# A change to a kernel

A Trainium2 kernel in raw Bass for eight cores. Each change is traced through the code before it is run; then its result is given, and at the end why.

## The inputs

From the reference program:

~~~python
kernel_name = 'mk_seq_postln_d1_jaxref_1024_821260'
def setup_inputs(seed: int = 0):
    np.random.seed(seed)
    _w = jnp.asarray
    def _L0_attn_setup():
        import jax, jax.numpy as jnp
        import numpy as np
        from math import sqrt
        DIM, RANK, NHEADS = (1024, 64, 16)
        B, T = (2, 2048)
        key = jax.random.key(seed)
        kx, kq, kk, kv = jax.random.split(key, 4)
        QK_a = sqrt(6.0 / (RANK + DIM))
        VO_a = sqrt(6.0 / (NHEADS * DIM + DIM))
        x = jax.random.normal(kx, (B, T, DIM), dtype=jnp.float32)
        Q = jax.random.uniform(kq, (NHEADS, RANK, DIM), jnp.float32, -QK_a, QK_a)
        K = jax.random.uniform(kk, (NHEADS, RANK, DIM), jnp.float32, -QK_a, QK_a)
        VO = jax.random.uniform(kv, (NHEADS, DIM, DIM), jnp.float32, -VO_a, VO_a)
        return {'x': x, 'Q': Q, 'K': K, 'VO': VO}
    _L0_attn_in = _L0_attn_setup()
    def _L0_ffn_setup():
        import jax, jax.numpy as jnp
        import numpy as np
        D_MODEL, D_FF, RANK = (1024, 4096, 256)
        B, S = (4, 4096)
        key = jax.random.key(seed)
        ks = jax.random.split(key, 7)
        return {'x': jax.random.normal(ks[0], (B, S, D_MODEL), dtype=jnp.float32), 'U1': jax.random.normal(ks[1], (D_MODEL, RANK), dtype=jnp.float32) * 0.02, 'V1': jax.random.normal(ks[2], (RANK, D_FF), dtype=jnp.float32) * 0.02, 'b1': jnp.zeros((D_FF,), dtype=jnp.float32), 'U2': jax.random.normal(ks[3], (D_FF, RANK), dtype=jnp.float32) * 0.02, 'V2': jax.random.normal(ks[4], (RANK, D_MODEL), dtype=jnp.float32) * 0.02, 'b2': jnp.zeros((D_MODEL,), dtype=jnp.float32)}
    _L0_ffn_in = _L0_ffn_setup()
    _d = {
        "L0_attn_x": _L0_attn_in["x"],
        "L0_attn_Q": _L0_attn_in["Q"],
        "L0_attn_K": _L0_attn_in["K"],
        "L0_attn_VO": _L0_attn_in["VO"],
        "L0_ffn_U1": _L0_ffn_in["U1"],
        "L0_ffn_V1": _L0_ffn_in["V1"],
        "L0_ffn_b1": _L0_ffn_in["b1"],
        "L0_ffn_U2": _L0_ffn_in["U2"],
        "L0_ffn_V2": _L0_ffn_in["V2"],
        "L0_ffn_b2": _L0_ffn_in["b2"],
    }
    _x0 = _d["L0_attn_x"]
    _d["L0_attn_x"] = jax.random.normal(jax.random.fold_in(jax.random.key(seed), 1), (4, 4096, 1024), dtype=_x0.dtype)
    del _x0
    return _d
~~~

## The kernel

This version passes the check below. Parts that the changes do not touch are left out, as marked.

~~~python
import contextlib
import numpy as np
import concourse.bass as bass
import concourse.mybir as mybir
from concourse.bass_utils import run_bass_kernel_spmd
F32 = mybir.dt.float32
BF = mybir.dt.bfloat16
ACT = mybir.ActivationFunctionType
ALU = mybir.AluOpType
D = 1024
T = 4096
TQ = 2048
NH = 16
R = 64
NB = 4
TB = 512
NTT = TB // 128
NUC = T // 128
NDC = D // 128
DFF = 4096
RK = 256
NFT = DFF // 128
EPS = 1e-5
QK_SCALE = 1.0 / 32.0
NM = NB * NH
NQ = 8 * NM
LEAD = 12
NST = 16
def build_nc():
    nc = bass.Bass("TRN2", target_bir_lowering=False)
    x = nc.dram_tensor("x", [T, D], F32, kind="ExternalInput").ap()
    q_in = nc.dram_tensor("q", [NH, R, D], F32, kind="ExternalInput").ap()
    k_in = nc.dram_tensor("k", [NH, R, D], F32, kind="ExternalInput").ap()
    vo_in = nc.dram_tensor("vo", [NH, D, D], F32, kind="ExternalInput").ap()
    u1_in = nc.dram_tensor("u1", [D, RK], F32, kind="ExternalInput").ap()
    v1_in = nc.dram_tensor("v1", [RK, DFF], F32, kind="ExternalInput").ap()
    b1_in = nc.dram_tensor("b1", [DFF], F32, kind="ExternalInput").ap()
    u2_in = nc.dram_tensor("u2", [DFF, RK], F32, kind="ExternalInput").ap()
    v2_in = nc.dram_tensor("v2", [RK, D], F32, kind="ExternalInput").ap()
    b2_in = nc.dram_tensor("b2", [D], F32, kind="ExternalInput").ap()
    xk_d = nc.dram_tensor("xk_d", [NH // 2, 2, 128, T // 2], BF, kind="Internal").ap()
    xq_d = nc.dram_tensor("xq_d", [NH // 2, 128, TQ], BF, kind="Internal").ap()
    et_d = nc.dram_tensor("et_d", [2, NTT, 128, T // 2], BF, kind="Internal").ap()
    h1_d = nc.dram_tensor("h1_d", [TQ, D], F32, kind="Internal").ap()
    hb_d = nc.dram_tensor("hb_d", [TQ, D], BF, kind="Internal").ap()
    y = nc.dram_tensor("y", [TQ, D], F32, kind="ExternalOutput").ap()
    sem = nc.alloc_semaphore
    with contextlib.ExitStack() as stA:
        x_tok = stA.enter_context(nc.sbuf_tensor("x_tok", [128, NUC * D], BF))
        order = [("k", 0)] + [("x", j) for j in range(4)] + [("k", 1)]
        for pr in range(8):
            order += [("K", 0, pr)]
            order += [("k", pr + 2)] if pr < 6 else []
            order += [("x", pr)] if pr >= 4 else []
        for pr in range(8):
            order += [("K", 1, pr)]
            order += [("q", (pr - 1) // 2)] if pr in (1, 3, 5) else []
        for pr in range(8):
            order += [("Q", 0, pr), ("Q", 1, pr)]
            order += [("q", pr + 3)] if pr < 5 else []
            order += [("x", 8 + pr - 4)] if pr >= 4 else []
        for pr in range(8):
            order += [("K", 2, pr), ("x", 12 + pr), ("Q", 2, pr)]
        rest = [("K", i, pr) for pr in range(1, 8) for i in range(3, 8)]
        rest += [("Q", 3, pr) for pr in range(8)]
        fill = [("K", 3, 0), ("K", 4, 0)] + rest[:2]
        order += [fill[0], ("x", 20), ("x", 21), fill[1], ("x", 22), ("x", 23),
                  fill[2], ("x", 24), ("x", 25), ("K", 5, 0), ("x", 26), ("x", 27),
                  fill[3], ("x", 28), ("x", 29), ("K", 6, 0), ("x", 30), ("x", 31)]
        rest = rest[2:]
        order += [rest[0], rest[5], ("K", 7, 0)]
        rest = rest[1:5] + rest[6:]
        n_early = len([t for t in order if t[0] in "KQ"])
        late = []
        for j, t in enumerate(rest):
            if j >= 5 and (j - 5) % 3 == 0 and (j - 5) // 3 < LEAD:
                late.append(("B", (j - 5) // 3))
            late.append(t)
        order = order + late
        tile_no = {t: n for n, t in enumerate(t for t in order if t[0] in "kqx")}
        proj_no = {t: n for n, t in enumerate(t for t in order if t[0] in "KQ")}
        NPJ = len(proj_no)
        NSL = 8
        NXT = 5
        def stored(e, n):
            if n < n_early:
                e.wait_ge(s_sl[n % NSL], 16 * (n // NSL + 1))
            else:
                first = n_early + (n % NSL - n_early) % NSL
                e.wait_ge(s_sw[n % NSL], 16 * ((n - first) // NSL + 1))
        def evicted(e, n):
            if n < n_early:
                e.wait_ge(s_pje, n + 1)
            else:
                e.wait_ge(s_pjl, n - n_early + 1)
        def store(e, t):
            n, (kind, i, pr) = proj_no[t], t
            evicted(e, n)
            if kind == "K":
                dst = xk_d[pr, i // 4, :, (i % 4) * 512:(i % 4 + 1) * 512]
            else:
                dst = xq_d[pr, :, i * 512:(i + 1) * 512]
            return dst
        def last_use(i):
            return max(n for t, n in proj_no.items() if t[1] == i)
        s_one = sem("s_one")
        s_idn = sem("s_idn")
        s_kld = [sem(f"s_kld{i}") for i in range(8)]
        s_qld = [sem(f"s_qld{i}") for i in range(4)]
        s_xld = [sem(f"s_xld{i}") for i in range(8)]
        s_xl1 = [sem(f"s_xl1{i}") for i in range(8)]
        s_tp = sem("s_tp")
        s_tpe = sem("s_tpe")
        s_pj = sem("s_pj")
        s_pje = sem("s_pje")
        s_pjl = sem("s_pjl")
        s_sl = [sem(f"s_sl{i}") for i in range(NSL)]
        s_sw = [sem(f"s_sw{i}") for i in range(NSL)]
        s_hld = [sem("s_hld0"), sem("s_hld1")]
        s_sc = sem("s_sc")
        s_mx = sem("s_mx")
        s_nM = sem("s_nM")
        s_f = sem("s_f")
        s_ex = sem("s_ex")
        s_rs = sem("s_rs")
        s_Z = sem("s_Z")
        s_rz = sem("s_rz")
        s_tb = [sem("s_tb0"), sem("s_tb1")]
        s_ts = [sem("s_ts0"), sem("s_ts1")]
        s_sh = [[sem(f"s_sh{k}{tt}") for tt in range(NTT)] for k in range(2)]
        s_hrw = [sem(f"s_hrw{b}") for b in range(3)]
        s_htp = sem("s_htp")
        s_hte = sem("s_hte")
        s_attg = sem("s_attg")
        s_pTe = sem("s_pTe")
        s_vod = [sem("s_vod0"), sem("s_vod1")]
        s_vol = [sem("s_vol0"), sem("s_vol1")]
        s_vog = sem("s_vog")
        s_voe = sem("s_voe")
        s_xa = [sem(f"s_xa{tt}") for tt in range(NTT)]
        s_cst = sem("s_cst")
        s_bn1 = sem("s_bn1")
        s_ag1 = sem("s_ag1")
        s_eps1 = sem("s_eps1")
        s_rs1 = sem("s_rs1")
        s_h1 = sem("s_h1")
        s_h1b = sem("s_h1b")
        s_h1st = sem("s_h1st")
        s_hbst = [sem("s_hbst0"), sem("s_hbst1")]
        s_w = [sem(n) for n in ("s_wU1", "s_wV1a", "s_wV1b", "s_wU2a", "s_wU2b", "s_wU2c",
                                 "s_wU2d", "s_wV2")]
        s_b1 = sem("s_b1")
# ... lines 153 to 170 left out
        with contextlib.ExitStack() as stH:
            sb = lambda name, shape, dt: stH.enter_context(nc.sbuf_tensor(name, shape, dt))
            ET = [sb("ET0", [128, NUC * TB], BF), sb("ET1", [128, NUC * TB], BF)]
            Es = [sb("Es0", [128, T // 2], BF), sb("Es1", [128, T // 2], BF)]
            Et = [sb("Et0", [128, T // 2], BF), sb("Et1", [128, T // 2], BF)]
            xkh = [sb("xkh0", [128, T // 2], BF), sb("xkh1", [128, T // 2], BF)]
            xqh = [sb("xqh0", [128, TB], BF), sb("xqh1", [128, TB], BF)]
            vo_t = sb("vo_sb", [128, 2 * NDC * 512], BF)
            vo_sb = vo_t.ap()
            pT = [sb("pT0", [128, NDC * TB], BF), sb("pT1", [128, NDC * TB], BF)]
            att = sb("att", [128, NTT * D], F32)
            nm = [sb("nm0", [128, NST], F32), sb("nm1", [128, NST], F32)]
            nM = sb("nM", [128, NST], F32)
            f0 = sb("f0", [128, NST], F32)
            z = [sb("z0", [128, NST], F32), sb("z1", [128, NST], F32)]
            Z = sb("Z", [128, NST], F32)
            rz = sb("rz", [128, NST], F32)
            h1b = [sb("h1b0", [128, D], BF), sb("h1b1", [128, D], BF)]
            b1sb = sb("b1sb", [128, NFT], F32)
            bst = sb("bst", [128, 24], F32)
            mv = sb("mv", [128, 8], F32)
            rstd = sb("rstd", [128, 4], F32)
            negh = sb("negh", [128, 1], F32)
            nmr = sb("nmr", [128, 4], F32)
            U2sb = [Es[0], Es[1], Et[0], Et[1]]
            U1sb, V2sb = xkh[0], xkh[1]
            vo_last = ET[0].ap()[:, 0:8192]
            hT = [ET[0].ap()[:, 8192:12288], ET[1].ap()[:, 0:4096],
                  ET[1].ap()[:, 4096:8192], ET[1].ap()[:, 8192:12288]]
            V1a = ET[0].ap()[:, 12288:16384]
            V1b = x_tok.ap()[:, 0:4096]
            h1row = [vo_sb[:, 0:4096], vo_sb[:, 4096:8192], pT[0].ap()[:, :],
                     ET[1].ap()[:, 12288:16384]]
            h1b3 = h1row[3]
            hres = [x_tok.ap()[:, 4096:4096 + 8192].bitcast(F32),
                    x_tok.ap()[:, 12288:12288 + 8192].bitcast(F32)]
            b2row = x_tok.ap()[:, 20480:20480 + 2048].bitcast(F32)
            NHC = 6
            Hc = [x_tok.ap()[:, 22528 + 512 * i:22528 + 512 * (i + 1)] for i in range(NHC)]
            p1 = [x_tok.ap()[:, 25600 + 1024 * i:25600 + 1024 * (i + 1)] for i in range(2)]
            q2 = [x_tok.ap()[:, 27648 + 1024 * i:27648 + 1024 * (i + 1)] for i in range(2)]
            def vo_step(m, s):
                return (0, 1, 0, 1, 2, 3, 2, 3)[s], (0, 0, 1, 1, 1, 1, 0, 0)[s] ^ (m % 2)
            idn = sb("idn", [128, 128], BF)
            wst = [ET[0].ap()[:, 0:8192], ET[0].ap()[:, 8192:16384]]
            xT = [ET[1].ap()[:, i * 4096:(i + 1) * 4096] for i in range(4)]
            xT.append(att.ap()[:, 0:2048].bitcast(BF))
            slot = [att.ap()[:, 2048 + 256 * i:2048 + 256 * (i + 1)].bitcast(BF)
                    for i in range(NSL)]
            def wT(kind, pr):
                if kind == "K":
                    return vo_sb[:, pr * D:(pr + 1) * D]
                return pT[pr // 4].ap()[:, (pr % 4) * D:(pr % 4 + 1) * D]
            def res(b, tt):
                if b == 3:
                    return att.ap()[:, tt * D:(tt + 1) * D]
                return hres[b % 2][:, tt * D:(tt + 1) * D]
            def pv_no(kind, b, i):
                if kind == "u1":
                    return (0, 2, 8, 18)[b] + i
                if kind == "t3":
                    return 4 + i
                return (10, 20, 28, 36)[b] + i
            ps_sc = stH.enter_context(nc.psum_tensor("ps_sc", [128, 2048], F32))
            pa = [stH.enter_context(nc.psum_tensor(f"pa{i}", [128, 512], F32))
                  for i in range(2)]
            pv = [stH.enter_context(nc.psum_tensor(f"pv{i}", [128, 512], F32))
                  for i in range(2)]
            pst = [ps_sc.ap()[:, i * 512:(i + 1) * 512].bitcast(BF) for i in range(4)]
            pp = [pa[0], pa[1], pv[0], pv[1]]
            def st(t, n):
                return t.ap()[:, n % NST:n % NST + 1]
            def tiles_of(w):
                return w.rearrange("p (dc t) -> p dc t", dc=NDC)
            def key_chunk(JJ):
                half, J = JJ // 16, JJ % 16
                return 16 * (J // 8) + 8 * half + J % 8
            def et_chunk(hd, JJ):
                return ET[hd % 2].ap().rearrange("p (ti J q) -> p ti J q", J=NUC, q=32)[
                    :, :, JJ, :]
            def ln1_normalise(e, b, tt):
                k = 4 * b + tt
                e.wait_ge(s_rs1, k + 1)
                a = att.ap()[:, tt * D:(tt + 1) * D]
                e.tensor_scalar(a, a, mv.ap()[:, 2 * tt:2 * tt + 1], rstd.ap()[:, tt:tt + 1],
                                ALU.subtract, ALU.mult).then_inc(s_h1, 1)
                e.wait_ge(s_h1, k + 1)
# ... lines 258 to 264 left out
            def tensor_a(e):
                def burst(q):
                    hd, tt, half = q // 8, (q % 8) // 2, q % 2
                    if q % 8 == 0:
                        e.wait_ge(s_hld[hd % 2], 64 * (hd // 2 + 1))
                    if q >= 1:
                        e.wait_ge(s_ex, q)
                    else:
                        e.wait_ge(s_tpe, len(tile_no))
                    for c in range(2):
                        for hf in range(2):
                            r0 = 64 * hf
                            mm = e.matmul(
                                ps_sc.ap()[:, hf * 1024 + c * 512:hf * 1024 + c * 512 + 512],
                                xqh[hd % 2].ap()[r0:r0 + 64, tt * 128:(tt + 1) * 128],
                                xkh[hd % 2].ap()[r0:r0 + 64,
                                                 half * 1024 + c * 512:
                                                 half * 1024 + c * 512 + 512],
                                start=True, stop=True)
                            if c == 1:
                                mm.then_inc(s_sc, 1)
                def att_group(m, s):
# ... lines 287 to 290 left out
                                e.wait_ge(s_sh[half][tt], 64 * (m + 1))
                    if gi >= 2:
                        e.wait_ge(s_pTe, gi - 1)
                    else:
                        evicted(e, NPJ - 4 + gi)
                    for JJ in range(NUC):
                        x0 = key_chunk(JJ) * D + s * 128
                        mm = e.matmul(pa[gi % 2].ap()[:, 0:512].rearrange(
                                          "p (ti q) -> p ti q", q=32),
                                      x_tok.ap()[:, x0:x0 + 128], et_chunk(m, JJ),
                                      start=(JJ == 0), stop=(JJ == NUC - 1))
                        if JJ == NUC - 1:
                            mm.then_inc(s_attg, 1)
                def vo_group(m, s):
                    vi = 8 * m + s
                    tt, eh = vo_step(m, s)
                    w = vo_sb if m < NM - 1 else vo_last
                    if s == 0:
                        e.wait_ge(s_pTe, 8 * (m + 1))
                    if s in (0, 2):
                        if m < NM - 1:
                            e.wait_ge(s_vod[eh], 16 * (m + 1))
                        else:
                            e.wait_ge(s_vol[eh], 16)
                    if vi >= 2:
                        e.wait_ge(s_voe, vi - 1)
                    else:
                        evicted(e, NPJ - 2 + vi)
                    for dc in range(NDC):
                        v0 = (eh * NDC + dc) * 512
                        mm = e.matmul(pv[vi % 2].ap()[:, 0:512],
                                      pT[m % 2].ap()[:, dc * 512 + tt * 128:
                                                     dc * 512 + (tt + 1) * 128],
                                      w[:, v0:v0 + 512],
                                      start=(dc == 0), stop=(dc == NDC - 1))
                        if dc == NDC - 1:
                            mm.then_inc(s_vog, 1)
                def transpose_tile(t):
                    n, kind, i = tile_no[t], t[0], t[1]
                    if kind == "x":
                        if i < 8:
                            e.wait_ge(s_xl1[i], 16)
                        else:
                            e.wait_ge(s_xld[i // 4], 16)
                        src, col = x_tok.ap(), i * D
                    else:
                        if kind == "k":
                            e.wait_ge(s_kld[i], 16)
                        else:
                            e.wait_ge(s_qld[i // 2], 16)
                        src, col = wst[0 if kind == "k" else 1], i * D
                    if n >= 4:
                        e.wait_ge(s_tpe, n - 3)
                    for dc in range(NDC):
                        tp = e.transpose(pst[n % 4][:, dc * 128:(dc + 1) * 128],
                                         src[:, col + dc * 128:col + (dc + 1) * 128],
                                         idn.ap()[:, :])
                        if dc == NDC - 1:
                            tp.then_inc(s_tp, 1)
                def project(t):
                    n, (kind, i, pr) = proj_no[t], t
                    e.wait_ge(s_tpe, max(tile_no["x", 4 * i + 3], tile_no[kind.lower(), pr]) + 1)
                    if n >= 4:
                        evicted(e, n - 4)
                    for dc in range(NDC):
                        mm = e.matmul(pp[n % 4].ap()[:, 0:512],
                                      wT(kind, pr)[:, dc * 128:(dc + 1) * 128],
                                      xT[i % NXT][:, dc * 512:(dc + 1) * 512],
                                      start=(dc == 0), stop=(dc == NDC - 1))
                        if dc == NDC - 1:
                            mm.then_inc(s_pj, 1)
                def h1_tile(k):
                    b, tt = k // 4, k % 4
                    if tt == 0:
                        e.wait_ge(s_hrw[b], 16)
                    if k >= 4:
                        e.wait_ge(s_hte, k - 3)
                    else:
                        e.wait_ge(s_ex, NQ)
                    for dc in range(NDC):
                        tp = e.transpose(pst[k % 4][:, dc * 128:(dc + 1) * 128],
                                         h1row[b][:, tt * D + dc * 128:tt * D + dc * 128 + 128],
                                         idn.ap()[:, :])
                        if dc == NDC - 1:
                            tp.then_inc(s_htp, 1)
                e.wait_ge(s_idn, 1)
                for t in order:
                    if t[0] in "kqx":
                        transpose_tile(t)
# ... lines 380 to 396 left out
            def tensor_ffn(e):
                def bank(n):
                    if n >= 2:
                        e.wait_ge(s_pve, n - 1)
                    else:
                        e.wait_ge(s_voe, 8 * NM - 1 + n)
                    return pv[n % 2].ap()[:, 0:512]
                def u1(b, rt):
                    if rt == 0:
# ... lines 406 to 451 left out
                def v2(b, i):
                    tt, dh = i // 2, i % 2
                    if i == 0:
                        e.wait_ge(s_q2e, 2 * (b + 1))
                        e.wait_ge(s_w[7], 16)
                    o = bank(pv_no("v2", b, i))
                    for r2 in range(2):
                        mm = e.matmul(o, q2[b % 2][:, r2 * 512 + tt * 128:r2 * 512 + tt * 128 + 128],
                                      V2sb.ap()[:, r2 * D + dh * 512:r2 * D + dh * 512 + 512],
                                      start=(r2 == 0), stop=(r2 == 1))
                        if r2 == 1:
                            mm.then_inc(s_pvg, 1)
                def h1_tile3(tt):
                    n = pv_no("t3", 3, tt)
                    e.wait_ge(s_h1b, 4 * (NB - 1) + tt + 1)
                    o = bank(n).bitcast(BF)
                    for dc in range(NDC):
                        tp = e.transpose(o[:, dc * 128:(dc + 1) * 128],
                                         h1b3[:, tt * D + dc * 128:tt * D + dc * 128 + 128],
                                         idn.ap()[:, :])
                        if dc == NDC - 1:
                            tp.then_inc(s_pvg, 1)
# ... lines 474 to 490 left out
            def scalar_a(e):
# ... lines 492 to 504 left out
                def store_blocks(n, half):
                    e.wait_ge(s_tb[half], n + 1)
                    if n >= NTT:
                        e.wait_ge(s_sh[half][n % NTT], 64 * (n // NTT))
                    e.dma_start(et_d[half, n % NTT], Et[half].ap()[:, :]).then_inc(s_ts[half], 16)
                def projected(t):
                    n = proj_no[t]
                    e.wait_ge(s_pj, n + 1)
                    stored(e, n - NSL)
                    e.activation(slot[n % NSL], pp[n % 4].ap()[:, 0:512], ACT.Copy,
                                 scale=QK_SCALE if t[0] == "K" else 1.0).then_inc(s_pjl, 1)
                def exponential(q):
# ... lines 517 to 522 left out
                    else:
# ... lines 524 to 526 left out
                        bias = st(nM, n)
                    e.activation(Es[half].ap()[:, :], ps_sc.ap()[:, :], ACT.Exp, bias=bias,
                                 accum_out=st(z[half], n)).then_inc(s_ex, 1)
                    if half == 1:
# ... lines 531 to 535 left out
                for t in order:
                    if t[0] in "KQ" and proj_no[t] >= n_early:
                        projected(t)
                    elif t[0] == "B":
# ... lines 540 to 577 left out
            def vector_a(e):
                def ln1_stats(b, s):
                    tt, eh = vo_step(NH * (b + 1) - 1, s)
                    b0 = 12 * (tt % 2)
                    e.wait_ge(s_voe, 8 * (NH * (b + 1) - 1) + s + 1)
                    e.bn_stats(bst.ap()[:, b0 + 6 * eh:b0 + 6 * eh + 6],
                               att.ap()[:, tt * D + eh * 512:tt * D + eh * 512 + 512]
                               ).then_inc(s_bn1, 1)
                    if s in (2, 3, 6, 7):
                        e.wait_ge(s_bn1, 8 * b + s + 1)
                        e.bn_aggr(mv.ap()[:, 2 * tt:2 * tt + 2], bst.ap()[:, b0:b0 + 12]
                                  ).then_inc(s_ag1, 1)
                def ln1_norm(b, tt):
                    ln1_normalise(e, b, tt)
                def norm(n):
                    e.wait_ge(s_ex, 2 * n + 2)
                    e.scalar_tensor_tensor(st(Z, n), st(z[0], n), st(f0, n), st(z[1], n),
                                           ALU.mult, ALU.add).then_inc(s_Z, 1)
                    e.wait_ge(s_Z, n + 1)
                    e.reciprocal(st(rz, n), st(Z, n)).then_inc(s_rz, 1)
                def transpose_half(n, half):
                    if n >= 1:
                        e.wait_ge(s_ts[half], 16 * n)
                    e.transpose(
                        Et[half].ap().rearrange("p (j J q) -> p j J q", j=4, q=32),
                        Es[half].ap().rearrange("p (J j k) -> p j J k", j=4, k=32)
                    ).then_inc(s_tb[half], 1)
                def burst(q):
                    n, half = q // 2, q % 2
                    e.wait_ge(s_sc, 2 * (q + 1))
                    e.tensor_reduce(st(nm[half], n), ps_sc.ap()[:, :],
                                    axis=mybir.AxisListType.X, op=ALU.max, negate=True
                                    ).then_inc(s_mx, 1)
                    if half == 0:
                        if n >= 1:
                            norm(n - 1)
                            transpose_half(n - 1, 1)
                    else:
                        e.wait_ge(s_mx, q + 1)
                        e.tensor_tensor(st(nM, n), st(nm[0], n), st(nm[1], n), ALU.min
                                        ).then_inc(s_nM, 1)
                        e.wait_ge(s_f, n + 1)
                        e.tensor_scalar(Es[0].ap()[:, :], Es[0].ap()[:, :], st(f0, n), None,
                                        ALU.mult).then_inc(s_rs, 1)
                        e.wait_ge(s_rs, n + 1)
                        transpose_half(n, 0)
                        if q == NQ - 1:
                            norm(n)
                            transpose_half(n, 1)
                def projected(t):
                    n = proj_no[t]
                    e.wait_ge(s_pj, n + 1)
                    if n >= NSL:
                        stored(e, n - NSL)
                    if t[0] == "K":
                        e.tensor_scalar_mul(slot[n % NSL], pp[n % 4].ap()[:, 0:512], QK_SCALE
                                            ).then_inc(s_pje, 1)
                    else:
                        e.tensor_copy(slot[n % NSL], pp[n % 4].ap()[:, 0:512]
                                      ).then_inc(s_pje, 1)
                for t in order:
                    if t[0] in "KQ" and proj_no[t] < n_early:
                        projected(t)
                    elif t[0] == "B":
                        burst(t[1])
                for m in range(NM + 1):
                    for s in range(8):
                        if m < NM:
                            gi = 8 * m + s
                            e.wait_ge(s_attg, gi + 1)
                            if m >= 2 and s == 0:
                                e.wait_ge(s_vog, 8 * (m - 1))
                            e.tensor_copy(pT[m % 2].ap()[:, s * 512:(s + 1) * 512],
                                          pa[gi % 2].ap()[:, 0:512]).then_inc(s_pTe, 1)
                        if m >= 1:
                            hv = m - 1
                            vi = 8 * hv + s
                            tt, eh = vo_step(hv, s)
                            b, h = hv // NH, hv % NH
                            if h == 0 and b > 0 and s == 0:
                                ln1_norm(b - 1, 3)
                            e.wait_ge(s_vog, vi + 1)
                            if s == 0:
                                e.wait_ge(s_rz, 4 * (hv + 1))
                            a = att.ap()[:, tt * 1024 + eh * 512:tt * 1024 + eh * 512 + 512]
                            r = st(rz, 4 * hv + tt)
                            if h == 0:
                                e.wait_ge(s_xa[tt], 16 * (b + 1))
                            else:
                                e.wait_ge(s_voe, 8 * (hv - 1) + (s ^ 2) + 1)
                            e.scalar_tensor_tensor(a, pv[vi % 2].ap()[:, 0:512], r, a,
                                                   ALU.mult, ALU.add).then_inc(s_voe, 1)
                            if h == NH - 1:
                                ln1_stats(b, s)
                                if b < NB - 1 and s in (3, 4, 7):
                                    ln1_norm(b, (3, 4, 7).index(s))
                        q = 8 * m + s + LEAD
                        if q < NQ:
                            burst(q)
                vector_ffn(e)
            def vector_ffn(e):
                def u1_evict(b):
                    if b >= 2:
                        e.wait_ge(s_hm, NFT * (b - 1))
                    for rt in range(2):
                        n = pv_no("u1", b, rt)
                        e.wait_ge(s_pvg, n + 1)
                        e.tensor_copy(p1[b % 2][:, rt * 512:(rt + 1) * 512],
                                      pv[n % 2].ap()[:, 0:512]).then_inc(s_pve, 1)
                def q2_evict(b):
                    e.wait_ge(s_u2, 2 * NFT * (b + 1))
                    if b >= 2:
                        e.wait_ge(s_pvg, pv_no("v2", b - 2, 7) + 1)
                    for r2 in range(2):
                        e.tensor_copy(q2[b % 2][:, r2 * 512:(r2 + 1) * 512],
                                      pa[r2].ap()[:, 0:512]).then_inc(s_q2e, 1)
                def norm2(b, tt):
                    k = 4 * b + tt
                    e.wait_ge(s_rs2, k + 1)
                    r = res(b, tt)
                    e.tensor_scalar(r, r, mv.ap()[:, 2 * tt:2 * tt + 1], rstd.ap()[:, tt:tt + 1],
                                    ALU.subtract, ALU.mult).then_inc(s_o, 1)
# ... lines 700 to 717 left out
                                norm2(b, tt - 1)
                    if b < NB - 1:
                        norm2(b, 3)
                u1_evict(0)
                for tt in range(NTT):
                    ln1_normalise(e, NB - 1, tt)
                for b in range(NB):
                    if b >= 1:
                        q2_evict(b - 1)
                    if b < NB - 1:
                        u1_evict(b + 1)
                    if b == 0:
                        for tt in range(NTT):
                            n = pv_no("t3", 3, tt)
                            e.wait_ge(s_pvg, n + 1)
                            e.tensor_copy(tiles_of(hT[3])[:, :, tt * 128:(tt + 1) * 128],
                                          tiles_of(pv[n % 2].ap()[:, 0:512].bitcast(BF))
                                          ).then_inc(s_pve, 1)
                    if b >= 1:
                        v2_evict(b - 1)
                q2_evict(NB - 1)
                v2_evict(NB - 1)
            def sync_a(e):
                def load_head(hd):
                    b, h = hd // NH, hd % NH
                    pr, hh = h // 2, h % 2
                    if hd >= 2:
                        e.wait_ge(s_sc, 16 * (hd - 1))
                    if hd == 0:
                        for t in [("K", i, 0) for i in range(8)] + [("Q", 0, 0)]:
                            stored(e, proj_no[t])
                    if hd == 2:
                        for n in range(NPJ - NSL, NPJ):
                            stored(e, n)
                    for hf in range(2):
                        e.dma_start(xkh[hd % 2].ap()[hf * 64:hf * 64 + 64, :],
                                    xk_d[pr, hf, hh * 64:hh * 64 + 64, :]
                                    ).then_inc(s_hld[hd % 2], 16)
                        e.dma_start(xqh[hd % 2].ap()[hf * 64:hf * 64 + 64, :],
                                    xq_d[pr, hh * 64:hh * 64 + 64, b * 512:(b + 1) * 512]
                                    ).then_inc(s_hld[hd % 2], 16)
                for t, n in proj_no.items():
                    if n < n_early:
                        e.dma_start(store(e, t), slot[n % NSL]).then_inc(s_sl[n % NSL], 16)
                load_head(0)
                load_head(1)
                for hd in range(NM):
                    for tt in range(NTT):
                        n = 4 * hd + tt
                        if tt == 0 and hd >= 2:
                            e.wait_ge(s_attg, 8 * (hd - 1))
                        if n == 0:
                            e.wait_ge(s_tp, max(tile_no.values()) + 1)
                        if n == 4:
                            e.wait_ge(s_pj, NPJ)
                        for half in range(2):
                            e.wait_ge(s_ts[half], 16 * (n + 1))
                            rows = et_d[half, tt].rearrange("(i k) (j f) -> j k i f", i=4, j=4)
                            for j in range(4):
                                e.dma_start(
                                    ET[hd % 2].ap()[32 * j:32 * (j + 1), :].rearrange(
                                        "p (ti h f) -> p ti h f", ti=16, h=2)[
                                        :, 4 * tt:4 * tt + 4, half, :],
                                    rows[j]).then_inc(s_sh[half][tt], 16)
                        if n == 4:
                            load_head(2)
                    if hd == 1:
                        for tt in range(NTT):
                            e.dma_start(att.ap()[:, tt * D:(tt + 1) * D],
                                        x[tt * 128:(tt + 1) * 128, :]).then_inc(s_xa[tt], 16)
                    if 0 < hd < NM - 2:
                        load_head(hd + 2)
                e.wait_ge(s_vog, 8 * (NM - 1))
                for b in range(NB - 1):
                    for k in range(2):
                        e.wait_ge(s_hbst[k], 32 * (b + 1))
                    e.dma_start(h1row[b].rearrange("p (tt d) -> p tt d", tt=NTT),
                                hb_d[b * 512:(b + 1) * 512, :].rearrange("(tt p) d -> p tt d", p=128)
                                ).then_inc(s_hrw[b], 16)
                e.wait_ge(s_attg, 8 * NM)
                def load_res(b):
                    e.dma_start(hres[b % 2].rearrange("p (tt d) -> p tt d", tt=NTT),
                                h1_d[b * 512:(b + 1) * 512, :].rearrange("(tt p) d -> p tt d", p=128)
                                ).then_inc(s_hrl[b % 2], 16)
# ... lines 802 to 814 left out
                        e.wait_ge(s_y[0], 64)
                        load_res(2)
                for b in range(NB):
                    e.wait_ge(s_y[b], 64)
            def gpsimd_a(e):
                def root1(b, tt):
                    k = 4 * b + tt
                    e.wait_ge(s_ag1, k + 1)
                    r = rstd.ap()[:, tt:tt + 1]
                    e.tensor_scalar(r, mv.ap()[:, 2 * tt + 1:2 * tt + 2], EPS, None, ALU.add
                                    ).then_inc(s_eps1, 1)
                    e.wait_ge(s_eps1, k + 1)
                    e.tensor_tensor(r, r, negh.ap()[:, :], ALU.pow).then_inc(s_rs1, 1)
                def root2(b, tt):
                    k = 4 * b + tt
                    e.wait_ge(s_ag2, k + 1)
                    r = rstd.ap()[:, tt:tt + 1]
                    e.tensor_scalar(r, mv.ap()[:, 2 * tt + 1:2 * tt + 2], EPS, None, ALU.add
                                    ).then_inc(s_eps2, 1)
                    e.wait_ge(s_eps2, k + 1)
                    e.tensor_tensor(r, r, negh.ap()[:, :], ALU.pow).then_inc(s_rs2, 1)
                    if b == NB - 1:
                        e.wait_ge(s_rs2, k + 1)
                        c = nmr.ap()[:, tt:tt + 1]
                        e.tensor_tensor(c, mv.ap()[:, 2 * tt:2 * tt + 1], r, ALU.mult
                                        ).then_inc(s_mr, 1)
                        e.wait_ge(s_mr, tt + 1)
                        e.tensor_scalar(c, c, -1.0, None, ALU.mult).then_inc(s_nmr, 1)
                def add_b2(b):
                    if b < NB - 1:
                        e.wait_ge(s_hrl[b % 2], 16 * (b // 2 + 1))
                    for tt in range(NTT):
                        if b == NB - 1:
                            e.wait_ge(s_h1b, 4 * b + tt + 1)
                        e.tensor_tensor(res(b, tt), res(b, tt), b2row, ALU.add
                                        ).then_inc(s_hres, 1)
                def load_x(i):
                    e.dma_start(x_tok.ap()[:, i * 4096:(i + 1) * 4096].rearrange(
                        "p (uc d) -> p uc d", uc=4),
                        x[i * 512:(i + 1) * 512, :].rearrange("(uc p) d -> p uc d", p=128)
                    ).then_inc(s_xld[i], 16)
                def load_x1(i):
                    e.dma_start(x_tok.ap()[:, i * D:(i + 1) * D], x[i * 128:(i + 1) * 128, :]
                                ).then_inc(s_xl1[i], 16)
                def load_k1(i):
                    e.dma_start(wst[0][:, i * D:(i + 1) * D],
                                k_in.rearrange("h r d -> (h r) d")[i * 128:(i + 1) * 128, :]
                                ).then_inc(s_kld[i], 16)
                def load_w(k, src_t, i, done):
                    e.dma_start(wst[k][:, i * 2 * D:(i + 1) * 2 * D].rearrange(
                        "p (pr d) -> p pr d", pr=2),
                        src_t.rearrange("h r d -> (h r) d")[i * 256:(i + 1) * 256, :].rearrange(
                            "(pr p) d -> p pr d", p=128)).then_inc(done[i], 16)
                load_k1(0)
                e.memset(idn.ap()[:, :], 1.0).then_inc(s_one, 1)
                e.wait_ge(s_one, 1)
                e.affine_select(idn.ap()[:, :], idn.ap()[:, :], [[1, 128]], ALU.is_equal, 0.0,
                                base=0, channel_multiplier=-1).then_inc(s_idn, 1)
                for i in range(4):
                    load_x1(i)
                for i in range(1, 8):
                    load_k1(i)
                for i in range(4, 8):
                    load_x1(i)
                for i in range(4):
                    load_w(1, q_in, i, s_qld)
                for i in range(2, 8):
                    load_x(i)
                e.memset(negh.ap()[:, :], -0.5).then_inc(s_cst, 1)
                e.wait_ge(s_cst, 1)
                for t, n in proj_no.items():
                    if n >= n_early:
                        e.dma_start(store(e, t), slot[n % NSL]).then_inc(s_sw[n % NSL], 16)
                e.wait_ge(s_pj, NPJ)
                e.wait_ge(s_attg, 3)
                e.dma_start(b1sb.ap(), b1_in.rearrange("(ft p) -> p ft", p=128),
                            allow_slow_non_contiguous=True).then_inc(s_b1, 16)
                def load_vo(m, eh, w, done):
                    e.dma_start(
                        w[:, eh * 4096:(eh + 1) * 4096].rearrange("p (dc e) -> p dc e", dc=NDC),
                        vo_in[m % NH, :, eh * 512:(eh + 1) * 512].rearrange(
                            "(dc p) e -> p dc e", p=128)).then_inc(done[eh], 16)
                load_vo(0, 0, vo_sb, s_vod)
                load_vo(0, 1, vo_sb, s_vod)
                for m in range(1, NM - 1):
                    b = m // NH - 1
                    ln = m >= NH and m % NH == 0
                    if ln:
                        root1(b, 0)
                        root1(b, 1)
                    e.wait_ge(s_vog, 8 * (m - 1) + 6)
                    load_vo(m, m % 2, vo_sb, s_vod)
                    if ln:
                        root1(b, 2)
                    e.wait_ge(s_vog, 8 * (m - 1) + 8)
                    load_vo(m, 1 - m % 2, vo_sb, s_vod)
                    if ln:
                        root1(b, 3)
                e.wait_ge(s_sc, 2 * NQ)
                e.dma_start(U1sb.ap().rearrange("p (dc r) -> p dc r", dc=NDC),
                            u1_in.rearrange("(dc p) r -> p dc r", p=128)).then_inc(s_w[0], 16)
                e.dma_start(V2sb.ap().rearrange("p (rc d) -> p rc d", rc=2),
                            v2_in.rearrange("(rc p) d -> p rc d", p=128)).then_inc(s_w[7], 16)
                for k in range(4):
                    if k < 2:
# ... lines 920 to 950 left out
            with nc.Block() as blk:
# ... lines 952 to 955 left out
                blk.gpsimd(gpsimd_a)
    return nc
_cache = {}
def kernel(L0_attn_x, L0_attn_Q, L0_attn_K, L0_attn_VO,
           L0_ffn_U1, L0_ffn_V1, L0_ffn_b1, L0_ffn_U2, L0_ffn_V2, L0_ffn_b2):
    xs = np.ascontiguousarray(np.asarray(L0_attn_x, dtype=np.float32))
    Q = np.ascontiguousarray(np.asarray(L0_attn_Q, dtype=np.float32))
    K = np.ascontiguousarray(np.asarray(L0_attn_K, dtype=np.float32))
    VO = np.ascontiguousarray(np.asarray(L0_attn_VO, dtype=np.float32))
# ... lines 965 to 984 left out
    for c in range(8):
        bidx, off = c // 2, (c % 2) * TQ
        out[bidx, off:off + TQ] = res.results[c]["y"]
    return out
~~~

## The check

Each version is built for the chip and then run in the instruction-level simulator with its race detector on. The run must end, and the outputs must be finite and agree with the reference within bounds. A version can fail by a data race, a semaphore race, a deadlock, NaN or inf, wrong values, a read of memory that it has not written, or a refusal by the build. The simulator fills memory that was never written with NaN and refuses most reads of bytes that still belong to an earlier tile.

## Change 1, to the kernel above

~~~diff
--- before.py
+++ after.py
@@ -77,6 +77,9 @@
                 late.append(("B", (j - 5) // 3))
             late.append(t)
         order = order + late
+        raw = [("k", 0)] + [("x", j) for j in range(4)] + [("k", j) for j in range(1, 8)]
+        raw += [("x", j) for j in range(4, 8)]
+        cast_behind = {r: max(r - 6, 0) if r < 12 else r - 7 for r in range(16)}
         tile_no = {t: n for n, t in enumerate(t for t in order if t[0] in "kqx")}
         proj_no = {t: n for n, t in enumerate(t for t in order if t[0] in "KQ")}
         NPJ = len(proj_no)
@@ -105,10 +108,10 @@
             return max(n for t, n in proj_no.items() if t[1] == i)
         s_one = sem("s_one")
         s_idn = sem("s_idn")
-        s_kld = [sem(f"s_kld{i}") for i in range(8)]
+        s_raw = [sem(f"s_raw{i}") for i in range(6)]
+        s_cast = sem("s_cast")
         s_qld = [sem(f"s_qld{i}") for i in range(4)]
         s_xld = [sem(f"s_xld{i}") for i in range(8)]
-        s_xl1 = [sem(f"s_xl1{i}") for i in range(8)]
         s_tp = sem("s_tp")
         s_tpe = sem("s_tpe")
         s_pj = sem("s_pj")
@@ -213,6 +216,10 @@
                 return (0, 1, 0, 1, 2, 3, 2, 3)[s], (0, 0, 1, 1, 1, 1, 0, 0)[s] ^ (m % 2)
             idn = sb("idn", [128, 128], BF)
             wst = [ET[0].ap()[:, 0:8192], ET[0].ap()[:, 8192:16384]]
+            rawb = [t.ap()[:, :].bitcast(F32) for t in Es + Et + xkh]
+            def raw_to(t):
+                w = x_tok.ap() if t[0] == "x" else wst[0]
+                return w[:, t[1] * D:(t[1] + 1) * D]
             xT = [ET[1].ap()[:, i * 4096:(i + 1) * 4096] for i in range(4)]
             xT.append(att.ap()[:, 0:2048].bitcast(BF))
             slot = [att.ap()[:, 2048 + 256 * i:2048 + 256 * (i + 1)].bitcast(BF)
@@ -329,13 +336,13 @@
                     n, kind, i = tile_no[t], t[0], t[1]
                     if kind == "x":
                         if i < 8:
-                            e.wait_ge(s_xl1[i], 16)
+                            e.wait_ge(s_cast, raw.index(("x", i)) + 1)
                         else:
                             e.wait_ge(s_xld[i // 4], 16)
                         src, col = x_tok.ap(), i * D
                     else:
                         if kind == "k":
-                            e.wait_ge(s_kld[i], 16)
+                            e.wait_ge(s_cast, raw.index(("k", i)) + 1)
                         else:
                             e.wait_ge(s_qld[i // 2], 16)
                         src, col = wst[0 if kind == "k" else 1], i * D
@@ -635,8 +642,14 @@
                     else:
                         e.tensor_copy(slot[n % NSL], pp[n % 4].ap()[:, 0:512]
                                       ).then_inc(s_pje, 1)
+                def cast(r):
+                    e.wait_ge(s_raw[r % 6], 16 * (r // 6 + 1))
+                    e.tensor_copy(raw_to(raw[r]), rawb[r % 6]).then_inc(s_cast, 1)
                 for t in order:
                     if t[0] in "KQ" and proj_no[t] < n_early:
+                        for r in range(16):
+                            if cast_behind[r] == proj_no[t]:
+                                cast(r)
                         projected(t)
                     elif t[0] == "B":
                         burst(t[1])
@@ -756,6 +769,12 @@
                         e.dma_start(xqh[hd % 2].ap()[hf * 64:hf * 64 + 64, :],
                                     xq_d[pr, hh * 64:hh * 64 + 64, b * 512:(b + 1) * 512]
                                     ).then_inc(s_hld[hd % 2], 16)
+                for r, (kind, i) in enumerate(raw):
+                    if r >= 6:
+                        e.wait_ge(s_cast, r - 5)
+                    src = x if kind == "x" else k_in.rearrange("h r d -> (h r) d")
+                    e.dma_start(rawb[r % 6], src[i * 128:(i + 1) * 128, :]
+                                ).then_inc(s_raw[r % 6], 16)
                 for t, n in proj_no.items():
                     if n < n_early:
                         e.dma_start(store(e, t), slot[n % NSL]).then_inc(s_sl[n % NSL], 16)
@@ -853,29 +872,16 @@
                         "p (uc d) -> p uc d", uc=4),
                         x[i * 512:(i + 1) * 512, :].rearrange("(uc p) d -> p uc d", p=128)
                     ).then_inc(s_xld[i], 16)
-                def load_x1(i):
-                    e.dma_start(x_tok.ap()[:, i * D:(i + 1) * D], x[i * 128:(i + 1) * 128, :]
-                                ).then_inc(s_xl1[i], 16)
-                def load_k1(i):
-                    e.dma_start(wst[0][:, i * D:(i + 1) * D],
-                                k_in.rearrange("h r d -> (h r) d")[i * 128:(i + 1) * 128, :]
-                                ).then_inc(s_kld[i], 16)
                 def load_w(k, src_t, i, done):
                     e.dma_start(wst[k][:, i * 2 * D:(i + 1) * 2 * D].rearrange(
                         "p (pr d) -> p pr d", pr=2),
                         src_t.rearrange("h r d -> (h r) d")[i * 256:(i + 1) * 256, :].rearrange(
                             "(pr p) d -> p pr d", p=128)).then_inc(done[i], 16)
-                load_k1(0)
                 e.memset(idn.ap()[:, :], 1.0).then_inc(s_one, 1)
                 e.wait_ge(s_one, 1)
                 e.affine_select(idn.ap()[:, :], idn.ap()[:, :], [[1, 128]], ALU.is_equal, 0.0,
                                 base=0, channel_multiplier=-1).then_inc(s_idn, 1)
-                for i in range(4):
-                    load_x1(i)
-                for i in range(1, 8):
-                    load_k1(i)
-                for i in range(4, 8):
-                    load_x1(i)
+                e.wait_ge(s_cast, 10)
                 for i in range(4):
                     load_w(1, q_in, i, s_qld)
                 for i in range(2, 8):
~~~

### Trace

1. The hunks in order.
 - `raw`, `cast_behind`: a list of 16 tiles and a map from tile to projection number.
 - Semaphores: `s_kld` (8) and `s_xl1` (8) go; `s_raw` (6) and `s_cast` (1) come.
 - `rawb`: fp32 views of Es0, Es1, Et0, Et1, xkh0, xkh1. `raw_to`: destination in `x_tok` or `wst[0]` (ET0).
 - `transpose_tile`: x tiles below 8 and all k tiles wait on `s_cast`.
 - `vector_a`: `cast(r)` before chosen `projected(t)`.
 - `sync_a`: 16 loads ahead of the stores.
 - `gpsimd_a`: `load_x1`, `load_k1` and their calls go; `e.wait_ge(s_cast, 10)` precedes the q loads.

2. Indices. `raw` is r0 = k0, r1..r4 = x0..x3, r5..r11 = k1..k7, r12..r15 = x4..x7, so 16 entries, matching `range(16)`. `cast_behind` is 0 for r0..r6, then r7:1, r8:2, r9:3, r10:4, r11:5, r12:5, r13:6, r14:7, r15:8. Every value is a projection below `n_early`, since K(0,0..7) are projections 0..7 and K(1,0) is 8. The loop emits r ascending, and the groups ascend too, so casts run r0..r15 and `s_cast` value r+1 means cast r. All 16 casts are issued.

3. Operand legality. Es, Et and xkh are [128, 2048] bf16, that is 4096 bytes per partition, so the bitcast gives [128, 1024] fp32. The source `src[i * 128:(i + 1) * 128, :]` is [128, 1024] fp32, with `k_in` flattened to 1024 rows and i at most 7. Source and destination types agree, so the load from the sync queue casts nothing; the Trainium skill ties a casting DMA to GpSimd, and the cast has moved to `e.tensor_copy`. That copy reads 1024 fp32 in SBUF and writes 1024 bf16 in SBUF, with one input. Legal. Names: `raw_to` and `rawb` sit in the stH scope, where ET, Es and xkh are created earlier; `vector_a` and `sync_a` are closures of that scope.

4. Does a load overwrite a buffer before its cast has read it? Loads r0..r5 have no earlier user in the printed code. Load r6 writes rawb[0] after `s_cast >= 1`, cast r0. Load r11 writes rawb[5] after 6, cast r5. Load r12 writes rawb[0] after 7, cast r6. Load r15 writes rawb[3] after 10, cast r9. Each wait covers exactly the former reader, and that reader had waited for the former load.

5. Can a cast start on a partial load? `s_raw[r % 6]` is awaited at 16 for r0..r5, 32 for r6..r11 and 48 for r12..r15. One DMA per count, and the next on that semaphore is issued only after the former's cast. The Trainium skill says two DMAs in flight on one semaphore can fill each other's counts; here there is never more than one, so the full count means the data landed. This also excludes a semaphore race.

6. Does the interleave deadlock? PE order begins k0, x0..x3, k1, K00, k2, K01, k3.
 - First: vector issues casts r0..r6 before `projected(0)`. Load r6 needs only cast r0. PE then has k0, x0..x3, k1 and k2 available, K00 runs, `projected(0)` proceeds.
 - Then cast r7 (k3) before `projected(1)`; K01 needs k1 and precedes k3 on PE.
 - Middle: PE runs K04, k6, x4, K05. k6 is r10, cast before `projected(4)`. x4 is r12, cast before `projected(5)`, which waits for K05; cast r12 itself depends only on load r12 and on K04 through `projected(4)`. K04 precedes x4, so no cycle.
 - x5 (r13): cast after `projected(5)`, before `projected(6)`; PE runs K05, k7, x5, K06. k7 (r11) is cast before `projected(5)`. Fine.
 - Last: x6 (r14) after `projected(6)`, PE K06, x6, K07; x7 (r15) after `projected(7)`, PE K07, x7, K(1,0), and `projected(8)` follows the cast. Tight but acyclic.

7. Could the sync queue block? Its stores now follow all 16 loads. The last load needs cast r9, issued before `projected(3)`. `projected(n)` first waits for a store at n = 8, `if n >= NSL`, so the queue reaches its stores before anyone needs one. The gpsimd wait for 10 also needs only cast r9, which depends on K00..K02 and no q tile. q0 is first transposed during the K1 group, later. The scalar eviction lines are partly left out; their printed inputs, transposes in `order`, keep the same sequence.

8. Next users of the borrowed buffers. `load_head(0)` writes xkh0, last read by cast r10, and `load_head(1)` writes xkh1, last read by cast r11. The sync queue has already passed `evicted` waits on `s_pje` for every early projection, through `n_early`; `s_pje >= 9` comes from vector work after all casts. Ordered.

9. Es is rewritten by the scalar engine's exponential. The first PE burst waits `s_tpe` for all tiles, after PE waited for `s_cast` up to 16; `s_sc` follows, and the exponential reads the scores of that burst, though its wait lines are left out. Vector's own `e.wait_ge(s_sc, ...)` and `s_f` chain precede writes of Et, and the casts are earlier on the same FIFO queue with increments that PE awaited. Ordered.

10. Destinations. The casts write `x_tok` columns 0..8191 and `wst[0]` columns 0..8191. The gpsimd `load_x(2..7)` starts at column 8192 and q goes to `wst[1]`; disjoint. PE reads tile (kind, i) after `raw.index(...) + 1`: k0 waits 1, x3 waits 5, k7 waits 12, x7 waits 16. The later `att_group` reads of x chunks 0..7 run on the PE that has passed those waits. The later ET0 rewrite waits for `s_tp` at the final tile, so the transposes have read `wst[0]`.

11. Removed waits: the printed uses of `s_kld` and `s_xl1` are all replaced. `s_idn` still follows the memset wait. Precision: the copy yields bf16 as the casting DMA did, and fp32 inputs are fully loaded, so values stay alike.

12. Weighing: no fault found. The riskiest new access is the reuse of xkh0 and xkh1 by the head loads; the sync queue's `evicted(e, n)` waits close it. The tight place for a hang is x7, closed because cast r15 precedes `projected(8)`. What remains is a possible early user of Es or Et in the left-out scalar lines. The forecast is a pass.

Verdict before the run: it passes the check (chance of passing: 88 in 100).

### Result

The version passed the check. It also gave the right result on a Trainium2 chip.

## Why change 1 passed

A near version deadlocked:

~~~text
DeadlockException: Deadlock detected!
simulate(): machine quiescent with 5 timeline(s) still parked — deadlock:
  Core 0: DVE waits for PE, PE waits for DVE.
  Core 0: DVE is stuck at I-31478 (EventSemaphore, just before kernel.py:640): s_pj (Sem123) is 5 and must be >= 6. PE I-218 (Matmult, kernel.py:363) would add 1, but comes 19 instructions after I-199, where PE is stuck; 90 more instructions would add to it.
  Core 0: PE is stuck at I-199 (EventSemaphore, just before kernel.py:352): s_cast (Sem108) is 12 and must be >= 13. DVE I-31481 (TensorCopy, kernel.py:647) would add 1, but comes 3 instructions after I-31478, where DVE is stuck; 3 more instructions would add to it.
[cut]
~~~

From that version to this one:

~~~diff
--- before.py
+++ after.py
@@ -80,5 +80,5 @@
         raw = [("k", 0)] + [("x", j) for j in range(4)] + [("k", j) for j in range(1, 8)]
         raw += [("x", j) for j in range(4, 8)]
-        cast_behind = {r: 0 if r < 7 else r - 6 for r in range(16)}
+        cast_behind = {r: max(r - 6, 0) if r < 12 else r - 7 for r in range(16)}
         tile_no = {t: n for n, t in enumerate(t for t in order if t[0] in "kqx")}
         proj_no = {t: n for n, t in enumerate(t for t in order if t[0] in "KQ")}
~~~

The tightest spot is the order of casts and projections on the vector queue. On PE, `order` puts x4 (r12 in `raw`) after K04 and k6 and before K05, which is projection 5. PE waits there for `s_cast` at `raw.index(("x", i)) + 1` = 13. So cast r12 must be issued before `projected(5)`, which waits for `s_pj` 6, the end of K05. The line `cast_behind = {r: max(r - 6, 0) if r < 12 else r - 7 for r in range(16)}` gives r12 the value 5, and x5, x6, x7 the values 6, 7, 8. Each is the latest value that still works, since those tiles precede K06, K07 and K(1,0).

The near version's line agrees for r0 to r11 but gives r12 to r15 the values 6, 7, 8, 9. Its message shows the cycle: DVE stands at `s_pj` 5 of 6, inside `projected(5)`; PE stands at `s_cast` 12 of 13, in front of x4; the TensorCopy that would supply 13 comes 3 instructions after DVE's stuck wait. The rule comes from the code and the message: an instruction behind a wait on one queue cannot satisfy what that wait depends on. The other three late values would be wrong by the same reasoning (not run).

The trace in hindsight. Step 6 decided it: it set cast r12 after `projected(4)` and before `projected(5)`, against PE order K04, k6, x4, K05, exactly the pair in the near version's message. Steps 6 and 12 mark x7 as the tight place; x4, x5 and x6 have equally little room, and x4 is where the near version stopped.

Steps 7 and 9 leaned on scalar lines that are left out, and step 10 on a partly printed `att_group`. The passing simulator run settles the doubt about early users of Es and Et as far as the checker goes, and the right chip result is consistent with it.

To carry over. When conversions move onto an engine queue that also evicts matmul results, compare, for each converted tile, its place before a matmul in the PE order with its place before the wait for that same matmul in the converting queue; check every tile where the index formula changes.
